# A change to a kernel

A Trainium2 kernel in raw Bass. Each change is traced through the code before it is run; then its result is given, and at the end why.

## The inputs

From the reference program:

~~~python
kernel_name = 'mk_conv_preact_d1_conv_nhwc256_de0d3d'
~~~

The reference program's inputs, by name, type and shape:

~~~text
x: float32 [4, 64, 64, 256]
L0_conv_coarse: float32 [4, 32, 32, 256]
L0_conv_attend_w: float32 [256, 256]
L0_conv_select_w: float32 [256, 256]
L0_conv_offset_w: float32 [512, 512]
L0_conv_om_w: float32 [3, 3, 512, 216]
L0_conv_om_b: float32 [216]
L0_conv_dcn_w: float32 [3, 3, 256, 256]
L0_conv_dcn_b: float32 [256]
~~~

## The kernel

This version passes the check below. Parts that the changes do not touch are left out, as marked.

~~~python
import concourse.bass as bass
from concourse import mybir
from contextlib import ExitStack
B, H, W, C = 4, 64, 64, 256
HC = H // 2
NG, NK = 8, 9
GK = NG * NK
NOM = 3 * GK
OMC = NOM // 2
CH = C // 128
HP = H + 2
CP = HC + 2
WIN = 8
WQ = WIN * WIN
LIMIT = 5.0
PADLO = 3
NWIN = 5
PADC = 42
SB = 8
NS = B * SB
ST = H * B // 4
SI = H // 4
# ... lines 23 to 34 left out
NT = 9
UNITS = 4
GH = NG // 2
def pad_rows(e, coarse, cpad, padded):
    hi = PADLO + HC
    for b in range(B):
        e.dma_start(cpad[b, PADLO:hi, PADLO:hi, :], coarse[b]).then_inc(padded, 16)
    for edge, rows in ((coarse[:, 0:1], cpad[:, 0:PADLO]), (coarse[:, HC - 1:HC], cpad[:, hi:PADC])):
        e.dma_start(rows[:, :, PADLO:hi, :].rearrange("b y x c -> b y (x c)"),
                    edge.rearrange("b y x c -> b y (x c)").broadcast_to([B, rows.shape[1], HC * C])).then_inc(padded, 16)
def pad_columns(e, cpad, rows_padded, padded):
    hi = PADLO + HC
    e.wait_ge(rows_padded, 16 * (B + 2))
    rows = cpad.rearrange("b y x c -> (b y) x c")
    for src, first, end in ((PADLO, 0, PADLO), (hi - 1, hi, PADC)):
        e.dma_start(rows[:, first:end, :], rows[:, src:src + 1, :].broadcast_to([B * PADC, end - first, C])
                    ).then_inc(padded, 16)
def statistics_and_weights(nc, x, attend_w, om_w, offset_w, ident_d, gmean_d, wf, wc, scale, shift):
    NT = 4
    NBUF = 4
    with ExitStack() as ctx:
        sb = lambda name, shape, dt=f32: ctx.enter_context(nc.sbuf_tensor(name, shape, dt))
        sem = lambda name: ctx.enter_context(nc.semaphore(name))
        ident = sb("ident0", [128, 128])
# ... lines 59 to 62 left out
        omw = sb("omw", [128, NK, NT, NOM])
# ... lines 64 to 69 left out
        bank = lambda name: ctx.enter_context(nc.psum_tensor(name, [128, 512], f32))
        wps = [bank(f"wps{i}") for i in range(2)]
        xps = [bank(f"xps{i}") for i in range(4)]
        small = bank("small")
        consts, w_loaded, omw_loaded = sem("consts"), sem("w_loaded"), sem("omw_loaded")
        x_loaded = [sem(f"x_loaded{i}") for i in range(NBUF)]
        turned, turned_out, merged, merged_out, w_hi = (
            sem(n) for n in ("turned", "turned_out", "merged", "merged_out", "w_hi"))
        row_sums = sem("row_sums")
        x_turned, counted = sem("x_turned"), sem("counted")
        chain, gm_done, gv_done, sd_done, att_done, gate_done = (
            sem(n) for n in ("chain", "gm_done", "gv_done", "sd_done", "att_done", "gate_done"))
# ... lines 82 to 88 stand in the diff
        FIRST_MID = len(products)
        products += [(h, mid[:, j - 1, dx], 0.5, [w_[:, h, j, dx] for w_ in wf])
                     for j in (1, 2) for h in range(CH) for dx in range(3)]
        PER = -(-len(products) // (NS // NBUF - 1))
        @block.sync
        def _(sp):
            sp.dma_start(ident[:], ident_d).then_inc(w_loaded, 16)
            sp.dma_start(ow[:], offset_w.rearrange("(i p) m -> p i m", p=128)).then_inc(w_loaded, 16)
            for n in range(NBUF):
                sp.dma_start(chunk[n][:], x_v[n]).then_inc(x_loaded[n], 16)
            sp.dma_start(omw[:], om_w.rearrange("u v (m p) o -> p (u v) m o", p=128)).then_inc(omw_loaded, 16)
            sp.dma_start(gmean[:], gmean_d).then_inc(consts, 16)
            sp.dma_start(att[:], attend_w.rearrange("(h p) f -> p h f", p=128)).then_inc(consts, 16)
# ... lines 102 to 106 left out
        def turn_weights(pe):
            pe.wait_ge(w_loaded, 32)
            for m in range(NT):
# ... lines 110 to 114 left out
                last.then_inc(turned, 1)
        def merge(pe, n):
# ... lines 117 to 119 left out
            rows, taps, _, _ = products[n]
# ... lines 121 to 130 left out
        def _(pe):
# ... lines 132 to 162 left out
        def _(act):
# ... lines 164 to 168 left out
        def _(pool):
            row = lambda dy: omw[:, 3 * dy:3 * dy + 3]
# ... lines 171 to 177 left out
        def _(dve):
            def count(g):
                for h in range(CH):
                    dve.wait_ge(x_turned, 2 * g + h + 1)
                    nc.vector.bn_stats(st[:, h, g // SB, g % SB, :], xps[2 * (g % 2) + h][:]).then_inc(counted, 1)
            def split(n):
                _, _, factor, parts = products[n]
                dve.wait_ge(merged, n + 1)
                made = wps[n % 2][:, 0:NOM]
                nc.vector.tensor_scalar(parts[0], made, factor, None, ALU.mult).then_inc(w_hi, 1)
                dve.wait_ge(w_hi, n + 1)
                nc.vector.scalar_tensor_tensor(out=parts[1], in0=made, scalar=factor, in1=parts[0].bitcast(f32),
                                               op0=ALU.mult, op1=ALU.subtract).then_inc(merged_out, 1)
            for m in range(NT):
                dve.wait_ge(turned, m + 1)
# ... lines 193 to 201 left out
            def link(ins, n):
                ins.then_inc(chain, 1)
# ... lines 204 to 215 left out
            link(nc.vector.tensor_scalar(flat(var), small[:, 8:16], GN_EPS, None, ALU.add), 6)
            dve.wait_ge(sd_done, 1)
            link(nc.vector.reciprocal(rstd[:], sd[:]), 7)
            link(nc.vector.tensor_tensor(mfine[:], dev[:], rstd[:], ALU.mult), 8)
            dve.wait_ge(gate_done, 1)
            link(nc.vector.scalar_tensor_tensor(out=flat(scale), in0=flat(gate), scalar=1.0, in1=flat(rstd),
                                                op0=ALU.add, op1=ALU.mult), 9)
            link(nc.vector.scalar_tensor_tensor(out=flat(shift), in0=flat(mg), scalar=-1.0, in1=flat(scale),
# ... lines 224 to 236 stand in the diff
        r = sb("r", [128, CH, 512])
# ... lines 238 to 264 stand in the diff
            end = c + NG
            if c // OMC == (end - 1) // OMC:
                return [(c, 0, NG)]
            return [(c, 0, OMC - c), (OMC, OMC - c, end - OMC)]
        def stored_before(b, n):
            own = (n - n % 2) // 2
            return 16 * (STORES * b + 8 * own + (3 if n % 2 == 0 and own else 0))
        def product(j):
            return conv[j // 2][0:OMC, 256 * (j % 2):256 * (j % 2) + 256]
        def w(e, sm, v):
            if not isinstance(v, int) or v > 0:
# ... lines 276 to 281 stand in the diff
            batch(0)
            between()
            with e.Fori(1, B - 1) as b:
                batch(b)
            batch(B - 1)
        block = ctx.enter_context(nc.Block())
        @block.sync
# ... lines 289 to 298 stand in the diff
                    at, step = (2 * k + t, 2 * NK) if t < 2 else (2 * GK + k, NK)
                    for c, first, m in bias_pieces(TAPC * k + NG * t):
                        src = bass.AP(tensor=om_b.tensor, offset=at + step * first, ap=[[step, m], [1, 1]])
                        sp.dma_start(omb[c % OMC:c % OMC + m, c // OMC:c // OMC + 1], src).then_inc(s["biased"], 16)
            def store_offsets(b, n):
                i = n % 2
                if known(b * SB + n):
                    w(sp, "omT_done", 2 * (b * SB + n + 1))
                    image = om_d[bass.ds(b, 1)].rearrange("o c y x -> (o c) y x")
                    def put(channels, y, x, part, o, own_rows, own_cols):
                        sp.dma_start(image[channels, y, x], omT[i][part, o, own_rows, own_cols]).then_inc(om_stored[i], 16)
                    def at(k, m=1):
                        c = TAPC * k
                        return slice(c, c + TAPC * m), slice(c % OMC, c % OMC + TAPC * m), c // OMC
                    rows, everything = slice(1 + 8 * n, 9 + 8 * n), slice(0, 8)
                    first, last = slice(0, 1), slice(W - 1, W)
# ... lines 315 to 317 left out
                    with nc.allow_non_contiguous_dma(reason="edge columns"):
# ... lines 319 to 322 left out
                        if n in (0, SB - 1):
                            own, beyond = (slice(0, 1), slice(0, 1)) if n == 0 else (slice(7, 8), slice(H + 1, H + 2))
                            here, there = (0, 6) if n == 0 else (6, 0)
                            src, dst = at(here, 3), at(there, 3)
                            put(dst[0], beyond, slice(1, W + 1), src[1], src[2], own, slice(0, W))
                            west, east = at(here), at(here + 2)
                            put(at(there + 2)[0], beyond, left, west[1], west[2], own, first)
                            put(at(there)[0], beyond, right, east[1], east[2], own, last)
            def batch(b):
                for n in range(SB):
# ... lines 333 to 341 stand in the diff
            for i in range(2):
                sp.wait_ge(om_stored[i], 16 * B * STORES)
        @block.tensor
        def _(pe):
            def turn_x(g, i):
                if known(g):
                    pe.wait_ge(x_ready[i % 2], 8 * (g - i % 2) + 16)
                    for h in range(CH):
                        w(pe, "r_done", 2 * (g - 1) + h + 1)
                        for t in range(4):
# ... lines 352 to 364 stand in the diff
                    w(pe, "xn_done", g + 1)
                    for fo in range(CH):
                        for h in range(CH):
                            last = nc.tensor.matmul(cal[fo][:], sel[:, h, 128 * fo:128 * fo + 128], xn[:, h, :],
# ... lines 369 to 389 stand in the diff
                for j in range(4):
                    k = 0
                    for wp, ip in PARTS:
                        for h in range(CH):
                            for dx in range(3):
                                last = nc.tensor.matmul(product(j), wf[wp][:, h, j, dx, OMC * o:OMC * (o + 1)],
                                                        fine[i % 2][ip][:, j, h, :, dx:dx + W],
                                                        start=(k == 0), stop=(k == 17))
# ... lines 398 to 435 stand in the diff
                        w(act, "x_turned", 2 * g + h + 1)
                        w(act, "r_done", 2 * (g - 1) + h + 1)
                        nc.scalar.copy(xs[:, h, :], cal[h][:]).then_inc(s["xs_done"], 1)
            def keep_slab(g, i):
                if known(g):
                    w(act, "mixed", 4 * (g - 1))
                    for fo in range(CH):
                        w(act, "cal_done", 2 * g + fo + 1)
                        nc.scalar.copy(slab[i % 2][:, fo, 1:9, 1:W + 1],
                                       cal[fo][:].rearrange("p (y x) -> p y x", y=8)).then_inc(s["slab_done"], 1)
            def keep_fine(g, i):
                if known(g):
                    w(act, "conv_done", 2 * (g - 1))
# ... lines 449 to 493 stand in the diff
                    pool.dma_start(r_d.rearrange("(h p) x -> p h x", p=128)[:, :, bass.ds(RPAD + 512 * g, 512)], r[:]
                                   ).then_inc(r_stored, 16)
            store_r(0, 0)
            store_r(1, 1)
            def batch(b):
                for n in range(SB):
                    g = b * SB + n
                    store_r(g + 2, n + 2)
            loop(pool, batch)
            pool.wait_ge(r_stored, 16 * NS)
        @block.vector
        def _(dve):
            def normalise(g, i, b):
                if known(g):
                    w(dve, "xs_done", 2 * (g + 1))
                    for h in range(CH):
# ... lines 510 to 545 stand in the diff
                    for fo in range(CH):
                        w(dve, "slab_done", 2 * g + fo + 1)
                        nc.vector.tensor_tensor(r[:, fo, :], cal[fo][:], xs[:, fo, :], ALU.add).then_inc(s["r_done"], 1)
            def halo(g, i):
                if known(g):
                    n = i % SB
                    own, before = slab[i % 2], slab[(i - 1) % 2]
                    if n == 0:
                        last = nc.vector.memset(own[:, :, 0, :], 0.0)
# ... lines 555 to 559 left out
                    last.then_inc(s["halo_done"], 1)
            def mix_rows(g, i):
                if known(g):
# ... lines 563 to 565 left out
                    def second_part(j):
                        w(dve, "fine_hi", 4 * g + j + 1)
                        nc.vector.tensor_tensor(fine[i % 2][1][:, j], mix[j % 2][:], fine[i % 2][0][:, j].bitcast(f32),
                                                ALU.subtract).then_inc(s["fine_lo"], 1)
                    for j, (a, op, b2) in enumerate(operands):
                        w(dve, "fine_lo", 4 * g + j - 1)
                        nc.vector.tensor_tensor(mix[j % 2][:], d(a), d(b2), op).then_inc(s["mixed"], 1)
                        if j > 0:
                            second_part(j - 1)
                    second_part(3)
            def rows_before(n):
                p = 4 * n % NRING
                return ((0, p, 1), (1, p, 3)) if n == 0 else ((0, NRING - 1, 1), (1, 0, 3)) if p == 0 else ((0, p - 1, 4),)
            def rows_after(n):
# ... lines 580 to 590 stand in the diff
                         ((0, 3.0, before), (0, 1.0, before)),
                         ((1, 1.0, before), (1, 1.0, after)),
                         ((2, 1.0, after), (2, 3.0, after)))
                for k, pair in enumerate(terms):
                    w(dve, "part_term", TERMS * g + k)
                    for t, (dy, factor, rows) in enumerate(pair):
                        for at, place, m in rows:
                            add_to = pr(t, at, m) if k > 0 else zr((0, 2)[t], place, m)
                            last = nc.vector.scalar_tensor_tensor(out=pr(t, at, m), in0=zr(dy, place, m), scalar=factor,
                                                                  in1=add_to, op0=ALU.mult, op1=ALU.add)
                    last.then_inc(s["part_term"], 1)
                w(dve, "part_term", TERMS * (g + 1))
                if n in (0, SB - 1):
# ... lines 604 to 609 stand in the diff
                    nc.vector.tensor_reduce(ext[:, :, bass.ds(g, 1)], omT[i % 2][:].rearrange("p o y x -> p o (y x)"),
# ... lines 611 to 648 stand in the diff
                    mix_rows(g + 1, n + 1)
                    normalise(g + 3, n + 3, b + (n + 3) // SB)
                    farthest(g - 1, n - 1)
                    add_products(b, n, 1)
            loop(dve, batch)
            farthest(NS - 1, SB - 1)
# ... lines 655 to 661 stand in the diff
            dve.wait_ge(s["flagged"], 3)
            nc.vector.tensor_scalar(flag[:], worst[:], LIMIT, None, ALU.is_gt).then_inc(s["flagged"], 1)
def sample_and_project(nc, cpad, om_d, r_d, dcn_w, dcn_b, ident_d, coords_d, flag, out):
    ctx = ExitStack()
    with ctx:
        sb = lambda name, shape, dt=f32: ctx.enter_context(nc.sbuf_tensor(name, shape, dt))
        sem = lambda name: ctx.enter_context(nc.semaphore(name))
        ident = sb("ident2", [128, 128])
# ... lines 670 to 673 left out
        bias = sb("bias", [128, CH])
# ... lines 675 to 678 left out
        lo = sb("lo", [128, 2, 2, GK])
        hi = om[:].rearrange("p x c -> p (x c)")[:, 0:4 * GK].rearrange("p (t x k) -> p t x k", t=2, x=2)
# ... lines 681 to 695 left out
        bank = lambda name: ctx.enter_context(nc.psum_tensor(name, [128, 512], f32))
        tb = [bank(f"tb{i}") for i in range(2)]
# ... lines 698 to 700 left out
        consts, tabled, const_set = (sem(n) for n in ("consts2", "tabled", "const_set"))
        wd_loaded = [sem(f"wd_loaded{h}") for h in range(CH)]
# ... lines 703 to 711 left out
        def keep_tables(dve):
            at = 0
            for table, rows in ((base_y, ST), (ctr_y, ST), (base_x, 2), (ctr_x, 2), (ctr_all, NWIN)):
                flat = table[:].rearrange("p a b -> p (a b)")
# ... lines 716 to 733 left out
        def load_offsets(e, s, shifted, signal):
            at = (s // SI) * ((NOM * HP - SI * 4) * HP) + s * (4 * HP)
            if not isinstance(at, int):
                at = e.snap(at)
            for k in range(NK):
                dy, dx = (k // 3 - 1, k % 3 - 1) if shifted else (0, 0)
                c = TAPC * (k % 5)
                for hx in range(2):
                    src = bass.AP(tensor=om_d.tensor,
# ... lines 743 to 798 left out
        PER = 3 * GH
        def tap_products(q, b, d, u):
            shape = [128, PER, WIN, WIN]
            first = GK // 2 * u + PER * d
# ... lines 803 to 810 left out
        def copy_batch(e, half, i, b):
            dst, src = wtT[half][:, 4 * i:4 * i + 4, :], tb[b][:].rearrange("p (i c) -> p i c", i=4)
            return nc.scalar.copy(dst, src) if e == "act" else nc.vector.tensor_copy(dst, src)
        THIRDS = ((0, 3), (3, 6), (6, 8))
# ... lines 815 to 817 left out
        def sample_blocks(half, v, window):
            for j in range(*THIRDS[v]):
                at = 4 * (j - THIRDS[v][0])
                for u in range(2):
                    for c in range(GH):
                        part = slice(WQ * u, WQ * (u + 1))
# ... lines 824 to 830 left out
        def turn_result(q, m):
            for c2 in range(-(-m // 128)):
                for fo in range(CH):
                    n, at = min(128, m), 256 * c2 + 128 * fo
# ... lines 835 to 840 left out
        def fast():
# ... lines 842 to 845 left out
            BASED, CLEARED = 16, 5
            FIRST_RUNS_AT, THIRD_RUN_AT = 1, 4
            def w(e, name, v):
                wait(e, sems[name], v)
            def h(e, name, v):
                hold(e, sems[name], v)
            def known(v, least, end):
                return not isinstance(v, int) or least <= v < end
# ... lines 854 to 997 left out
                g.memset(val[:, :, 0:3, 0:2, 1:W + 1], 0.0).then_inc(sems["cleared"], 1)
                g.memset(val[:, :, 3:6, 1, 1:W + 1], 0.0).then_inc(sems["cleared"], 1)
                for side_col in (0, W + 1):
                    g.memset(val[:, :, :, :, side_col], 0.0).then_inc(sems["cleared"], 1)
                g.memset(rt[:], 0.0).then_inc(sems["cleared"], 1)
# ... lines 1003 to 1110 left out
                            tap_products(2 * p + hx, hx, d, u).then_inc(sems["products"], 1)
# ... lines 1112 to 1171 left out
            def pe_fast(pe):
                todo = [(dy, half, dx, fo) for dy in (2, 1, 0) for half in range(CH) for dx in range(3) for fo in range(CH)]
                EACH = len(todo) // 2
# ... lines 1175 to 1232 left out
                            turn_result(p, m).then_inc(sems["turned"], 1)
# ... lines 1234 to 1247 left out
            def w(e, name, v):
                wait(e, sems[name], v)
# ... lines 1250 to 1308 left out
                                        tap_products(0, 0, d, u).then_inc(sems["products"], 1)
# ... lines 1310 to 1354 left out
                    turn_result(0, 256).then_inc(sems["turned"], 1)
# ... lines 1356 to 1389 left out
def conv_preact(nc, x, coarse, attend_w, select_w, offset_w, om_w, om_b, dcn_w, dcn_b, ident, gmean, coords, out):
    cpad = nc.dram_tensor("cpad", [B, PADC, PADC, C], f32, kind="Internal").ap()
    om_d = nc.dram_tensor("om_d", [B, NOM, HP, HP], f32, kind="Internal").ap()
    r_d = nc.dram_tensor("r_d", [CH * 128, RPAD + NPX], f32, kind="Internal").ap()
    with nc.sbuf_tensor("flag", [1, 1], i32) as flag:
        with ExitStack() as ctx:
            wf, wc = ([ctx.enter_context(nc.sbuf_tensor(f"{name}{q}", [128, CH, rows, 3, NOM], f32r)) for q in range(2)]
# ... lines 1397 to 1433 left out
~~~

## The check

Each version is built for the chip and then run in the instruction-level simulator with its race detector on. The run must end, and the outputs must be finite and agree with the reference within bounds. A version can fail by a data race, a semaphore race, a deadlock, NaN or inf, wrong values, a read of memory that it has not written, or a refusal by the build. The simulator fills memory that was never written with NaN and refuses most reads of bytes that still belong to an earlier tile.

## Change 1, to the kernel above

~~~diff
--- before.py
+++ after.py
@@ -82,7 +82,7 @@
         block = ctx.enter_context(nc.Block())
         x_v = x.rearrange("b h w c -> (b h w) c").rearrange("(n t p) c -> n p t c", p=128, t=4)
         flat = lambda t: t[:].rearrange("p h b -> p (h b)")
-        products = [(CH + h, omw[:, 3 * dy + dx], 0.5, [w_[:, h, dy, dx] for w_ in wc])
+        products = [(CH + h, omw[:, 3 * dy + dx], 0.125, [w_[:, h, dy, dx] for w_ in wc])
                     for h in range(CH) for dy in range(3) for dx in range(3)]
         products += [(h, omw[:, 6 * (j // 3) + dx], 1.0, [w_[:, h, j, dx] for w_ in wf])
                      for j in (0, 3) for h in range(CH) for dx in range(3)]
@@ -224,13 +224,15 @@
                                                 op0=ALU.mult, op1=ALU.mult), 10)
 def offsets_and_calibration(nc, x, coarse, select_w, om_b, ident_d, cpad, wf, wc, scale, shift, om_d, r_d, flag):
     NRING, TERMS = 16, 5
+    VW = W + 4
+    NU = B * HC // 8
     with ExitStack() as ctx:
         sb = lambda name, shape, dt=f32: ctx.enter_context(nc.sbuf_tensor(name, shape, dt))
         sem = lambda name: ctx.enter_context(nc.semaphore(name))
         ident = sb("ident1", [128, 128])
         sel = sb("sel", [128, CH, C])
         omb = sb("omb", [OMC, 2])
-        omb4 = sb("omb4", [OMC, 2])
+        omb32 = sb("omb32", [OMC, 2])
         chunk = [sb(f"xchunk{i}", [128, 4, C]) for i in range(2)]
         xs = sb("xs", [128, CH, 512])
         xn = sb("xn", [128, CH, 512])
@@ -238,27 +240,32 @@
         slab = [sb(f"slab{i}", [128, CH, 10, HP]) for i in range(2)]
         mix = [sb(f"mix{i}", [128, CH, 4, HP]) for i in range(2)]
         fine = [[sb(f"fine{i}_{q}", [128, 4, CH, 4, HP], f32r) for q in range(2)] for i in range(2)]
-        cs = [sb(f"cs{i}", [128, C]) for i in range(2)]
-        cT = sb("cT", [128, CH, 4, CP])
-        ux = sb("ux", [128, CH, 4, W])
-        up = [[sb(f"up{i}_{q}", [128, CH, 4, HP], f32r) for q in range(2)] for i in range(2)]
-        z = sb("z", [OMC, 3, 2, NRING, W])
-        part = sb("part", [OMC, 2, 2, 4, W])
+        cs = sb("cs", [128, 2, C])
+        cT = [[sb(f"cT{i}_{q}", [128, CH, 8, CP + 2], f32r) for q in range(2)] for i in range(2)]
+        z = sb("z", [OMC, 3, 2, NRING, VW])
+        rim = sb("rim", [OMC, 6, 2, B * HC + 1])
+        part = sb("part", [OMC, 2, 2, 4, VW])
         omT = [sb(f"omT{i}", [OMC, 2, 8, W]) for i in range(2)]
         ext = sb("ext", [OMC, 2, NS])
         far = sb("far", [OMC, 2])
         row = sb("row", [1, NOM])
         worst = sb("worst", [1, 1])
         bank = lambda name: ctx.enter_context(nc.psum_tensor(name, [128, 512], f32))
-        conv, zb, cal, tb = ([bank(f"{n}{i}") for i in range(2)] for n in ("conv", "zb", "cal", "turned"))
+        conv, cal = ([bank(f"{n}{i}") for i in range(2)] for n in ("conv", "cal"))
+        zb = [bank(f"zb{i}") for i in range(3)]
+        tb = bank("turned")
         names = ("consts cleared quartered rows_padded padded x_turned xs_done xn_done cal_done slab_done r_done "
-                 "halo_done mixed fine_hi fine_lo c_turned cT_done cT_edged ux_near ux_done up_hi_done up_done z_done "
-                 "z_out part_term edged conv_done conv_added omT_done ext_done flag_T flagged biased").split()
+                 "halo_done mixed fine_hi fine_lo c_turned c_hi c_lo rim_loaded rim_turned rim_hi rim_lo z_done "
+                 "z_out fixed part_term edged smoothed conv_done conv_added omT_done ext_done flag_T flagged "
+                 "biased").split()
         s = {n: sem(n) for n in names}
-        x_ready, c_ready, om_stored = ([sem(f"{n}{i}") for i in range(2)] for n in ("x_ready", "c_ready", "om_stored"))
-        r_stored = sem("r_stored")
+        x_ready, om_stored = ([sem(f"{n}{i}") for i in range(2)] for n in ("x_ready", "om_stored"))
+        r_stored, c_ready = sem("r_stored"), sem("c_ready")
         x_v = x.rearrange("b h w c -> (b h w) c").rearrange("(n t p) c -> n p t c", p=128, t=4)
-        c_v = coarse.rearrange("b h w c -> (b h w) c").rearrange("(n p) c -> n p c", p=128)
+        c_px = coarse.rearrange("b h w c -> (b h w) c")
+        rim_raw = mix[1][:].rearrange("p h y x -> p (h y x)")[:, 0:2 * C].rearrange("p (e c) -> p e c", e=2)
+        rim_c = [fine[1][q][:].rearrange("p j h y x -> p (j h y x)")[:, 0:2 * C].rearrange("p (h e n) -> p h e n", h=CH, e=2)
+                 for q in range(2)]
         BEHIND = 4
         STORES = SB // 2 * 8 + 3
         def bias_pieces(c):
@@ -276,6 +283,11 @@
                 e.wait_ge(s[sm] if isinstance(sm, str) else sm, v)
         def known(g):
             return not isinstance(g, int) or 0 <= g < NS
+        def unit_known(u):
+            return not isinstance(u, int) or 0 <= u < NU
+        def unit_rows(i):
+            return ((0, 1, 8),) if i % 2 == 0 else ((0, 9, 7), (7, 0, 1))
+        RIMS, GROUPS, CLEARED = 12, 12, 7
         def upto(g):
             return min(g, NS) if isinstance(g, int) else g
         def loop(e, batch, between=lambda: None):
@@ -289,10 +301,20 @@
         def _(sp):
             def load(g, i):
                 sp.dma_start(chunk[i][:], x_v[bass.ds(g, 1)].rearrange("o p t c -> (o p) t c")).then_inc(x_ready[i], 16)
-                sp.dma_start(cs[i][:], c_v[bass.ds(g, 1)].rearrange("o p c -> (o p) c")).then_inc(c_ready[i], 16)
+            def load_coarse(u):
+                if unit_known(u):
+                    w(sp, "c_turned", u + 1)
+                    first = HC * (8 * u + 1)
+                    for t in range(2):
+                        m = 96 if t == 1 and isinstance(u, int) and u == NU - 1 else 128
+                        sp.dma_start(cs[0:m, t], c_px[bass.ds(first + 128 * t, m)]).then_inc(c_ready, 16)
+            sp.dma_start(cs[0:HC, 0], c_px[0:HC]).then_inc(c_ready, 16)
+            sp.dma_start(ident[:], ident_d).then_inc(s["consts"], 16)
+            columns = coarse.rearrange("b h w c -> (b h) w c")
+            for e in range(2):
+                sp.dma_start(rim_raw[:, e], columns[:, (HC - 1) * e]).then_inc(s["rim_loaded"], 16)
             load(0, 0)
             load(1, 1)
-            sp.dma_start(ident[:], ident_d).then_inc(s["consts"], 16)
             sp.dma_start(sel[:], select_w.rearrange("(h p) f -> p h f", p=128)).then_inc(s["consts"], 16)
             with nc.allow_non_contiguous_dma(reason="216 bias values, once"):
                 for k, t in ((k, t) for k in range(NK) for t in range(3)):
@@ -333,9 +355,12 @@
                     g = b * SB + n
                     if known(g + 2):
                         w(sp, "x_turned", 2 * (g + 1))
-                        w(sp, "c_turned", g + 1)
                         load(g + 2, n % 2)
+                    if n % 2 == 0:
+                        load_coarse(b * (SB // 2) + n // 2 + 2)
                     store_offsets(b + (n - BEHIND) // SB, (n - BEHIND) % SB)
+            load_coarse(0)
+            load_coarse(1)
             loop(sp, batch)
             for n in range(BEHIND):
                 store_offsets(B - 1, SB - BEHIND + n)
@@ -352,13 +377,27 @@
                             last = nc.tensor.transpose(cal[h][:, 128 * t:128 * t + 128],
                                                        chunk[i % 2][:, t, 128 * h:128 * h + 128], ident[:])
                         last.then_inc(s["x_turned"], 1)
-            def turn_coarse(g, i):
-                if known(g):
-                    pe.wait_ge(c_ready[i % 2], 8 * (g - i % 2) + 16)
-                    w(pe, "cT_done", g)
+            def turn_first_row():
+                pe.wait_ge(c_ready, 16)
+                for h in range(CH):
+                    last = nc.tensor.transpose(tb[:, 256 * h:256 * h + HC], cs[0:HC, 0, 128 * h:128 * h + 128],
+                                               ident[0:HC, 0:HC])
+                last.then_inc(s["c_turned"], 1)
+            def turn_rims():
+                w(pe, "rim_loaded", 32)
+                for h in range(CH):
+                    for e in range(2):
+                        last = nc.tensor.transpose(zb[0][:, 256 * h + 128 * e:256 * h + 128 * e + 128],
+                                                   rim_raw[:, e, 128 * h:128 * h + 128], ident[:])
+                last.then_inc(s["rim_turned"], 1)
+            def turn_coarse(u):
+                if unit_known(u):
+                    pe.wait_ge(c_ready, 32 * u + 48)
+                    w(pe, "c_lo", u + 1)
                     for h in range(CH):
-                        last = nc.tensor.transpose(tb[0][:, 128 * h:128 * h + 128],
-                                                   cs[i % 2][:, 128 * h:128 * h + 128], ident[:])
+                        for t in range(2):
+                            last = nc.tensor.transpose(tb[:, 256 * h + 128 * t:256 * h + 128 * t + 128],
+                                                       cs[:, t, 128 * h:128 * h + 128], ident[:])
                     last.then_inc(s["c_turned"], 1)
             def calibrate(g, i):
                 if known(g):
@@ -369,21 +408,37 @@
                                                     start=(h == 0), stop=(h == CH - 1))
                         last.then_inc(s["cal_done"], 1)
             PARTS = ((0, 0), (0, 1), (1, 0))
-            def coarse_products(g, i, o):
-                if known(g):
-                    w(pe, "up_done", g + 1)
-                    for dy in range(3):
-                        q = 3 * o + dy
-                        w(pe, "z_out", 6 * g + q - 1)
-                        k = 0
-                        for wp, ip in PARTS:
-                            for h in range(CH):
-                                for dx in range(3):
-                                    last = nc.tensor.matmul(
-                                        zb[q % 2][0:OMC, 0:256], wc[wp][:, h, dy, dx, OMC * o:OMC * (o + 1)],
-                                        up[i % 2][ip][:, h, :, dx:dx + W], start=(k == 0), stop=(k == 17))
-                                    k += 1
-                        last.then_inc(s["z_done"], 1)
+            ODD, EVEN = (0, 2), (1,)
+            def rim_products():
+                w(pe, "rim_lo", 1)
+                for q, (o, dy, e) in enumerate((o, dy, e) for o in range(2) for dy in range(3) for e in range(2)):
+                    w(pe, "z_out", q - 1)
+                    pairs = [(wp, ip, h) for wp, ip in PARTS for h in range(CH)]
+                    for wp, ip, h in pairs:
+                        last = nc.tensor.matmul(zb[1 + q % 2][0:OMC, 0:128], wc[wp][:, h, dy, 2 * e, OMC * o:OMC * (o + 1)],
+                                                rim_c[ip][:, h, e], start=((wp, ip, h) == pairs[0]),
+                                                stop=((wp, ip, h) == pairs[-1]))
+                    last.then_inc(s["z_done"], 1)
+            def coarse_group(u, i, o, dy):
+                m = 1 if isinstance(u, int) and u < 0 else 8
+                for t, taps in enumerate((ODD, EVEN)):
+                    q = 6 * o + 2 * dy + t
+                    cols = CP
+                    bank = zb[q % 3]
+                    w(pe, "z_out", RIMS + GROUPS * (u + 1) + q - 2)
+                    terms = [(wp, ip, h, dx) for wp, ip in PARTS for h in range(CH) for dx in taps]
+                    for k, (wp, ip, h, dx) in enumerate(terms):
+                        first = dx // 2 if t == 0 else 0
+                        last = nc.tensor.matmul(bank[0:OMC, 0:m * cols].rearrange("p (y x) -> p y x", y=m),
+                                                wc[wp][:, h, dy, dx, OMC * o:OMC * (o + 1)],
+                                                cT[i % 2][ip][:, h, 0:m, first:first + cols],
+                                                start=(k == 0), stop=(k == len(terms) - 1))
+                    last.then_inc(s["z_done"], 1)
+            def coarse_groups(u, i, o, dys):
+                if unit_known(u):
+                    w(pe, "c_lo", u + 2)
+                    for dy in dys:
+                        coarse_group(u, i, o, dy)
             def convolve(g, i, o):
                 w(pe, "fine_lo", 4 * (g + 1))
                 w(pe, "omT_done", 2 * g + o)
@@ -398,38 +453,45 @@
                                 k += 1
                 last.then_inc(s["conv_done"], 1)
             pe.wait_ge(s["consts"], 16 * 2)
-            pe.wait_ge(s["cleared"], 6)
+            pe.wait_ge(s["cleared"], CLEARED)
+            turn_first_row()
+            turn_rims()
             turn_x(0, 0)
-            turn_coarse(0, 0)
             calibrate(0, 0)
             turn_x(1, 1)
-            turn_coarse(1, 1)
-            coarse_products(0, 0, 0)
+            rim_products()
+            w(pe, "c_lo", 1)
             calibrate(1, 1)
-            coarse_products(0, 0, 1)
+            for o in range(2):
+                for dy in range(3):
+                    coarse_group(-1, 1, o, dy)
+                if o == 0:
+                    turn_coarse(0)
             turn_x(2, 2)
-            turn_coarse(2, 2)
             for o in range(2):
-                coarse_products(1, 1, o)
+                coarse_groups(0, 0, o, range(3))
+            turn_coarse(1)
             def batch(b):
                 for n in range(SB):
                     g = b * SB + n
-                    turn_coarse(g + 3, n + 3)
+                    unit, i = b * (SB // 2) + n // 2 + 1, n // 2 + 1
+                    if n % 2 == 1:
+                        turn_coarse(unit + 1)
                     calibrate(g + 2, n + 2)
                     convolve(g, n, 0)
-                    coarse_products(g + 2, n + 2, 0)
+                    coarse_groups(unit, i, n % 2, range(0, 2))
                     turn_x(g + 3, n + 3)
                     convolve(g, n, 1)
-                    coarse_products(g + 2, n + 2, 1)
+                    coarse_groups(unit, i, n % 2, range(2, 3))
             loop(pe, batch)
             pe.wait_ge(s["flagged"], 1)
             for o in range(2):
-                last = nc.tensor.transpose(tb[0][0:1, OMC * o:OMC * (o + 1)], far[:, o:o + 1], ident[0:OMC, 0:OMC])
+                last = nc.tensor.transpose(tb[0:1, OMC * o:OMC * (o + 1)], far[:, o:o + 1], ident[0:OMC, 0:OMC])
             last.then_inc(s["flag_T"], 1)
         @block.scalar
         def _(act):
             act.wait_ge(s["biased"], 16 * (3 * NK + 1))
-            nc.scalar.mul(omb4[:], omb[:], 0.25).then_inc(s["quartered"], 1)
+            nc.scalar.mul(omb32[:], omb[:], 1.0 / 32).then_inc(s["quartered"], 1)
             def keep_x(g, i):
                 if known(g):
                     for h in range(CH):
@@ -449,45 +511,84 @@
                     for j in range(4):
                         w(act, "mixed", 4 * g + j + 1)
                         nc.scalar.copy(fine[i % 2][0][:, j], mix[j % 2][:]).then_inc(s["fine_hi"], 1)
-            def keep_z(g, i, o):
-                if known(g):
-                    w(act, "part_term", TERMS * (g - 2))
-                    for dy in range(3):
-                        q = 3 * o + dy
-                        w(act, "z_done", 6 * g + q + 1)
-                        dst = z[:, dy, o, 4 * (i % 4):4 * (i % 4) + 4, :].rearrange("p y x -> p (y x)")
+            def split_rims():
+                w(act, "rim_turned", 1)
+                nc.scalar.mul(rim_c[0].rearrange("p h e n -> p (h e n)"), zb[0][:], -4.0).then_inc(s["rim_hi"], 1)
+            def keep_rims():
+                for q in range(RIMS):
+                    w(act, "z_done", q + 1)
+                    nc.scalar.copy(rim[:, q // 2, q % 2, 0:B * HC], zb[1 + q % 2][0:OMC, 0:128]).then_inc(s["z_out"], 1)
+            def split_coarse(u, i):
+                if unit_known(u) or u == -1:
+                    m = 1 if isinstance(u, int) and u < 0 else 8
+                    src = tb[:].rearrange("p (h y x) -> p h y x", h=CH, y=8)[:, :, 0:m]
+                    w(act, "c_turned", u + 2)
+                    w(act, "z_done", RIMS + GROUPS * u if not isinstance(u, int) or u > 0 else 0)
+                    hi = cT[i % 2][0][:, :, 0:m]
+                    nc.scalar.copy(hi[:, :, :, 1:HC + 1], src).then_inc(s["c_hi"], 1)
+                    nc.scalar.copy(hi[:, :, :, 0:CP:CP - 1], src[:, :, :, 0:HC:HC - 1]).then_inc(s["c_hi"], 1)
+            def keep_group(u, i, o, dy):
+                rows = ((0, 0, 1),) if isinstance(u, int) and u < 0 else unit_rows(i)
+                m = sum(r[2] for r in rows)
+                for t in range(2):
+                    q = 6 * o + 2 * dy + t
+                    cols = CP
+                    w(act, "z_done", RIMS + GROUPS * (u + 1) + q + 1)
+                    made = zb[q % 3][0:OMC, 0:m * cols].rearrange("p (y x) -> p y x", y=m)
+                    for first, place, k in rows:
+                        dst = z[:, dy, o, place:place + k, 1 - t:1 - t + 2 * cols - 1:2]
+                        src = made[:, first:first + k]
                         if dy == 1:
-                            ins = nc.scalar.activation(dst, zb[q % 2][0:OMC, 0:256], ACT.Identity, bias=omb4[:, o:o + 1])
+                            ins = nc.scalar.activation(dst, src, ACT.Identity, bias=omb32[:, o:o + 1])
                         else:
-                            ins = nc.scalar.copy(dst, zb[q % 2][0:OMC, 0:256])
-                        ins.then_inc(s["z_out"], 1)
-            act.wait_ge(s["cleared"], 6)
+                            ins = nc.scalar.copy(dst, src)
+                    ins.then_inc(s["z_out"], 1)
+            def keep_groups(u, i, o, dys, read=0, edged=0):
+                if unit_known(u):
+                    w(act, "part_term", TERMS * read)
+                    w(act, "edged", edged)
+                    for dy in dys:
+                        keep_group(u, i, o, dy)
+            act.wait_ge(s["cleared"], CLEARED)
             act.wait_ge(s["quartered"], 1)
+            split_coarse(-1, 1)
+            split_rims()
             keep_x(0, 0)
             keep_slab(0, 0)
             keep_x(1, 1)
-            keep_z(0, 0, 0)
+            keep_rims()
             keep_slab(1, 1)
-            keep_z(0, 0, 1)
+            for o in range(2):
+                for dy in range(3):
+                    keep_group(-1, 1, o, dy)
+                if o == 0:
+                    split_coarse(0, 0)
             keep_x(2, 2)
             pad_rows(act, coarse, cpad, s["rows_padded"])
             keep_fine(0, 0)
             for o in range(2):
-                keep_z(1, 1, o)
+                keep_groups(0, 0, o, range(3))
+            split_coarse(1, 1)
             def batch(b):
                 for n in range(SB):
                     g = b * SB + n
+                    unit, i = b * (SB // 2) + n // 2 + 1, n // 2 + 1
+                    if n % 2 == 1:
+                        split_coarse(unit + 1, i + 1)
                     keep_slab(g + 2, n + 2)
-                    keep_z(g + 2, n + 2, 0)
+                    keep_groups(unit, i, n % 2, range(0, 2), g - n % 2 + 1, 2 * b + 1 if n == 0 else 0)
                     keep_x(g + 3, n + 3)
                     keep_fine(g + 1, n + 1)
-                    keep_z(g + 2, n + 2, 1)
+                    keep_groups(unit, i, n % 2, range(2, 3))
             loop(act, batch, lambda: pad_columns(act, cpad, s["rows_padded"], s["padded"]))
             act.wait_ge(s["padded"], 16 * 2)
         @block.gpsimd
         def _(pool):
-            for t in slab + [t for pair in up for t in pair]:
-                nc.gpsimd.memset(t[:].bitcast(f32), 0.0).then_inc(s["cleared"], 1)
+            for t in slab:
+                nc.gpsimd.memset(t[:], 0.0).then_inc(s["cleared"], 1)
+            for t in cT[0] + cT[1]:
+                nc.gpsimd.memset(t[:, :, :, CP:CP + 2].bitcast(f32), 0.0).then_inc(s["cleared"], 1)
+            nc.gpsimd.memset(rim[:, :, :, B * HC], 0.0).then_inc(s["cleared"], 1)
             def store_r(g, i):
                 if known(g):
                     w(pool, "r_done", 2 * (g + 1))
@@ -510,36 +611,31 @@
                         last = nc.vector.tensor_scalar(xn[:, h, :], xs[:, h, :], scale[:, h, bass.ds(b, 1)],
                                                        shift[:, h, bass.ds(b, 1)], ALU.mult, ALU.add)
                     last.then_inc(s["xn_done"], 1)
-            def upsample_columns(g, i):
-                if known(g):
-                    w(dve, "c_turned", g + 1)
-                    w(dve, "ux_done", g)
-                    nc.vector.tensor_copy(cT[:, :, :, 1:HC + 1],
-                                          tb[0][:, 0:256].rearrange("p (h y x) -> p h y x", h=CH, y=4)
-                                          ).then_inc(s["cT_done"], 1)
-                    w(dve, "cT_done", g + 1)
-                    rows = cT[:].rearrange("p h y x -> p (h y) x")
-                    nc.vector.tensor_copy(rows[:, :, 0:1], rows[:, :, 1:2])
-                    nc.vector.tensor_copy(rows[:, :, CP - 1:CP], rows[:, :, CP - 2:CP - 1]).then_inc(s["cT_edged"], 1)
-                    uxv = ux[:].rearrange("p h y (x t) -> p (h y) t x", t=2)
-                    w(dve, "up_done", g)
-                    for t in range(2):
-                        last = nc.vector.tensor_scalar(uxv[:, :, t, :], rows[:, :, 1:HC + 1], 0.75, None, ALU.mult)
-                    last.then_inc(s["ux_near"], 1)
-                    w(dve, "ux_near", g + 1)
-                    w(dve, "cT_edged", g + 1)
-                    for t in range(2):
-                        last = nc.vector.scalar_tensor_tensor(out=uxv[:, :, t, :], in0=rows[:, :, 2 * t:2 * t + HC], scalar=0.25,
-                                                              in1=uxv[:, :, t, :], op0=ALU.mult, op1=ALU.add)
-                    last.then_inc(s["ux_done"], 1)
-                    w(dve, "ux_done", g + 1)
-                    w(dve, "z_done", 6 * (g - 1))
-                    inner = lambda t: t[:].rearrange("p h y x -> p (h y) x")[:, :, 1:W + 1]
-                    hi, lo = up[i % 2]
-                    src = ux[:].rearrange("p h y x -> p (h y) x")
-                    nc.vector.tensor_copy(inner(hi), src).then_inc(s["up_hi_done"], 1)
-                    w(dve, "up_hi_done", g + 1)
-                    nc.vector.tensor_tensor(inner(lo), src, inner(hi).bitcast(f32), ALU.subtract).then_inc(s["up_done"], 1)
+            def rest_of_rims():
+                w(dve, "rim_hi", 1)
+                flat = lambda q: rim_c[q].rearrange("p h e n -> p (h e n)")
+                nc.vector.scalar_tensor_tensor(out=flat(1), in0=zb[0][:], scalar=-4.0, in1=flat(0).bitcast(f32),
+                                               op0=ALU.mult, op1=ALU.subtract).then_inc(s["rim_lo"], 1)
+            def rest_of_coarse(u, i):
+                if unit_known(u) or u == -1:
+                    m = 1 if isinstance(u, int) and u < 0 else 8
+                    src = tb[:].rearrange("p (h y x) -> p h y x", h=CH, y=8)[:, :, 0:m]
+                    hi, lo = (t[:, :, 0:m] for t in cT[i % 2])
+                    w(dve, "c_hi", 2 * (u + 2))
+                    w(dve, "z_done", RIMS + GROUPS * u if not isinstance(u, int) or u > 0 else 0)
+                    for to, at in ((slice(1, HC + 1), slice(0, HC)), (slice(0, CP, CP - 1), slice(0, HC, HC - 1))):
+                        last = nc.vector.tensor_tensor(lo[:, :, :, to], src[:, :, :, at], hi[:, :, :, to].bitcast(f32),
+                                                       ALU.subtract)
+                    last.then_inc(s["c_lo"], 1)
+            def fix_rims(u, i):
+                w(dve, "z_out", RIMS + GROUPS * (u + 2))
+                rows = ((0, 0, 1),) if isinstance(u, int) and u < 0 else unit_rows(i)
+                at = 8 * u + 1 if not isinstance(u, int) or u >= 0 else 0
+                for first, place, k in rows:
+                    ends = z[:].rearrange("p d o y x -> p (d o) y x")[:, :, place:place + k, 0:W + 3:W + 2]
+                    own = rim[:, :, :, bass.ds(at + first, k)].rearrange("p q e y -> p q y e")
+                    last = nc.vector.tensor_tensor(ends, ends, own, ALU.add)
+                last.then_inc(s["fixed"], 1)
             def add_x(g, i):
                 if known(g):
                     w(dve, r_stored, 16 * g)
@@ -580,11 +676,12 @@
                 p = 4 * n % NRING
                 return ((0, p + 1, 3), (3, p + 3, 1)) if n == SB - 1 else \
                     ((0, p + 1, 3), (3, 0, 1)) if p == NRING - 4 else ((0, p + 1, 4),)
-            def upsample_rows(g, n):
+            def upsample_rows(b, n):
+                g = b * SB + n
                 here, before, after = ((0, 4 * n % NRING, 4),), rows_before(n), rows_after(n)
                 zr = lambda dy, at, k: z[:, dy, :, at:at + k, :].rearrange("p o y x -> p o (y x)")
                 pr = lambda t, at, k: part[:, t, :, at:at + k, :].rearrange("p o y x -> p o (y x)")
-                w(dve, "z_out", 6 * upto(g + 2))
+                w(dve, "fixed", b * (SB // 2) + n // 2 + 2)
                 w(dve, "omT_done", 2 * g)
                 terms = (((1, 3.0, here), (1, 3.0, here)),
                          ((2, 3.0, here), (0, 3.0, here)),
@@ -604,6 +701,18 @@
                     t, dy, at, place = (0, 0, 0, 0) if n == 0 else (1, 2, 3, NRING - 1)
                     nc.vector.scalar_tensor_tensor(out=pr(t, at, 1), in0=zr(dy, place, 1), scalar=-4.0, in1=pr(t, at, 1),
                                                    op0=ALU.mult, op1=ALU.add).then_inc(s["edged"], 1)
+            def smooth_columns(b, n):
+                g = b * SB + n
+                w(dve, "part_term", TERMS * (g + 1))
+                if n in (0, SB - 1):
+                    w(dve, "edged", 2 * b + (1 if n == 0 else 2))
+                rows = part[:].rearrange("p t o y x -> p (t o y) x")
+                for k in range(3):
+                    if k:
+                        w(dve, "smoothed", 3 * g + k)
+                    m = W + 2 - k
+                    nc.vector.tensor_tensor(rows[:, :, 0:m], rows[:, :, 0:m], rows[:, :, 1:m + 1], ALU.add
+                                            ).then_inc(s["smoothed"], 1)
             def farthest(g, i):
                 if known(g):
                     w(dve, "omT_done", 2 * (g + 1))
@@ -611,38 +720,44 @@
                                             axis=AX.X, op=ALU.max, apply_absolute_value=True).then_inc(s["ext_done"], 1)
             def add_products(b, n, o):
                 g = b * SB + n
-                even, odd = (part[:, t, o].rearrange("p y x -> p (y x)") for t in range(2))
+                even, odd = (part[:, t, o, :, 0:W] for t in range(2))
+                made = lambda j: product(j).rearrange("p (y x) -> p y x", y=4)
                 w(dve, "conv_done", 2 * g + o + 1)
-                w(dve, "part_term", TERMS * (g + 1))
-                if n in (0, SB - 1):
-                    w(dve, "edged", 2 * b + (1 if n == 0 else 2))
-                nc.vector.tensor_tensor(even, even, product(0), ALU.add)
-                nc.vector.tensor_tensor(odd, odd, product(1), ALU.add).then_inc(s["conv_added"], 1)
+                w(dve, "smoothed", 3 * (g + 1))
+                nc.vector.tensor_tensor(even, even, made(0), ALU.add)
+                nc.vector.tensor_tensor(odd, odd, made(1), ALU.add).then_inc(s["conv_added"], 1)
                 w(dve, "conv_added", 4 * g + 2 * o + 1)
-                nc.vector.tensor_tensor(even, even, product(1), ALU.add)
-                nc.vector.tensor_tensor(odd, odd, product(2), ALU.subtract).then_inc(s["conv_added"], 1)
+                nc.vector.tensor_tensor(even, even, made(1), ALU.add)
+                nc.vector.tensor_tensor(odd, odd, made(2), ALU.subtract).then_inc(s["conv_added"], 1)
                 w(dve, "conv_added", 4 * g + 2 * o + 2)
                 w(dve, om_stored[n % 2], stored_before(b, n))
                 w(dve, "ext_done", g - 1)
                 for t, j, op in ((0, 2, ALU.add), (1, 3, ALU.subtract)):
                     last = nc.vector.tensor_tensor(
-                        omT[n % 2][:, o].rearrange("p (y t) x -> p t y x", t=2)[:, t], part[:, t, o],
-                        product(j).rearrange("p (y x) -> p y x", y=4), op)
+                        omT[n % 2][:, o].rearrange("p (y t) x -> p t y x", t=2)[:, t], (even, odd)[t], made(j), op)
                 last.then_inc(s["omT_done"], 1)
-            dve.wait_ge(s["cleared"], 6)
+            dve.wait_ge(s["cleared"], CLEARED)
+            rest_of_coarse(-1, 1)
+            rest_of_rims()
             for g in range(2):
                 normalise(g, g, 0)
-                upsample_columns(g, g)
                 add_x(g, g)
                 halo(g, g)
+            rest_of_coarse(0, 0)
+            fix_rims(-1, 1)
             normalise(2, 2, 0)
+            w(dve, "rim_turned", 1)
             mix_rows(0, 0)
-            upsample_columns(2, 2)
+            rest_of_coarse(1, 1)
             def batch(b):
                 for n in range(SB):
                     g = b * SB + n
-                    upsample_rows(g, n)
-                    upsample_columns(g + 3, n + 3)
+                    if n % 2 == 0:
+                        fix_rims(b * (SB // 2) + n // 2, n // 2)
+                    upsample_rows(b, n)
+                    smooth_columns(b, n)
+                    if n % 2 == 1:
+                        rest_of_coarse(b * (SB // 2) + (n + 3) // 2, (n + 3) // 2)
                     add_x(g + 2, n + 2)
                     halo(g + 2, n + 2)
                     add_products(b, n, 0)
@@ -655,7 +770,7 @@
             dve.wait_ge(s["ext_done"], NS)
             nc.vector.tensor_reduce(far[:], ext[:], axis=AX.X, op=ALU.max).then_inc(s["flagged"], 1)
             dve.wait_ge(s["flag_T"], 1)
-            nc.vector.tensor_copy(row[:], tb[0][0:1, 0:NOM]).then_inc(s["flagged"], 1)
+            nc.vector.tensor_copy(row[:], tb[0:1, 0:NOM]).then_inc(s["flagged"], 1)
             dve.wait_ge(s["flagged"], 2)
             nc.vector.tensor_reduce(worst[:], row[:].rearrange("p (k c) -> p k c", k=NK)[:, :, 0:2 * NG], axis=AX.XY, op=ALU.max
                                     ).then_inc(s["flagged"], 1)
~~~

### Trace

1. Hunks in order.
- `products` factor 0.5 becomes 0.125.
- `VW`=68 and `NU`=16 are added. `omb4` becomes `omb32`. `cs` becomes one [128,2,C] buffer, `cT` becomes two hi/lo pairs, and `ux` and `up` go. `z` and `part` widen to 68, and `rim` is new. PSUM is now conv×2, cal×2, zb×3, tb×1. `c_ready` is one semaphore. `rim_raw` lies in mix[1] and `rim_c` in fine[1].
- SP: `load_coarse`, rim loads.
- PE: `turn_first_row`, `turn_rims`, `turn_coarse`, `rim_products`, `coarse_group`.
- ACT: `split_rims`, `keep_rims`, `split_coarse`, `keep_group`. Pool: 7 memsets.
- DVE: `rest_of_*`, `fix_rims`, `smooth_columns`, changed `upsample_rows` and `add_products`.

2. Space. New tensors against old: cT 9216 + z 26112 + rim 6192 + part 4352 = 45872 bytes, where cT+ux+up+z+part took 40256. With wf/wc (72576, taking 4 and 3 rows) and the other printed buffers, the sum is about 201.5 KB. The Trainium skill (SBUF) gives about 208 KiB usable, or 212992 bytes, so it fits by about 11 KB. PSUM has 2+2+3+1 = 8 banks, exactly full. The largest output of `coarse_group`, 8×34 = 272 fp32, is inside one bank.

3. Scale. Is 0.125 consistent? Columns were scaled 0.75/0.25 in `ux`; now three additions of neighbours give 1,3,3,1, four times larger, so 0.5/4 = 0.125. The bias is added at every z position (both parities, dy==1), column sum 8, row sum 4: 32/32 = 1. It agrees.

4. Column geometry. z index p stands for x' = p−2. EVEN: `1-t`=0, p = 0,2..66 from cT[0:34] with dx=1. ODD: p = 1,3..67; dx=0 reads cT[0:34], dx=2 reads cT[1:35]. Column 34 is cleared by the memset of `CP:CP + 2`. All 68 columns of z are written. `smooth_columns` uses m = 66, 65, 64 and reads at most index 66, so y[x] = z[x]+3z[x+1]+3z[x+2]+z[x+3]. This is the bilinear kernel with replicated edges.

5. Coarse loads. `c_ready`: first row 16, then 32 per unit. `load_coarse(u)` waits `c_turned` ≥ u+1, so two units are never in flight together; PE waits 32u+48, the complete count (48, 80, ... 528). For u=15 the second half loads 96 partitions; the other 32 keep unit 14's finite data. No intermediate DMA count is relied upon.

6. tb and cT. `turn_coarse(u)` waits `c_lo` ≥ u+1, after both ACT copies (`c_hi` 2(u+1)) and DVE's subtraction. Rewriting cT waits `z_done` 12+12u: for u=1 that is 24, exactly units rims and −1 finished. For u=0 cT[0] is new. ACT and DVE read tb one after the other through `c_hi`.

7. zb. Rims alternate banks 1 and 2, waiting `z_out` ≥ q−1. The unit −1 groups wait 10, 11, 12, 13...: q=0 uses bank 0, whose last reader is `rest_of_rims`, covered by `rim_lo`; q=1 needs rim 10 copied (11); q=2 needs rim 11 copied (12); q=3 needs group 0 copied (13). Since 12 is a multiple of 3 this continues over units.

8. z ring. At (b,n), unit 4b+n//2+1 overwrites rows up to 8(unit−1) = 4(g−n%2). The last term reader is block g−n%2, and the wait is `TERMS * (g - n % 2 + 1)`. The edge read of slot 0 at n=0 is met by `edged` ≥ 2b+1, and slot 15 by the next batch's wait. `fixed` reaches 17 at the end and the last wait is 12+3+2 = 17.

9. Deadlock over the prologue? PE: first row, rims, x0, calibrate 0, x1, rim products, calibrate 1, unit −1 with `turn_coarse(0)` midway, x2, unit 0, `turn_coarse(1)`. ACT follows the same sequence. DVE's `normalise(1)` needs `keep_x(1)`, which precedes `keep_rims`; `rest_of_coarse(0)` needs `split_coarse(0)`, which comes after the o=0 groups. `mix_rows(0, 0)` needs x2 kept, and ACT reaches that before `keep_fine`. SP's `load_coarse(1)` waits `c_turned` 2, reached before x2 is needed. Batch trips n=0 and n=1 have their waits produced by earlier work: `c_turned` 3, `c_lo` 3, `part_term` 5. No cycle appears.

10. Aliases. mix[1] is rewritten only after `w(dve, "rim_turned", 1)`. fine[1] is rewritten by ACT after `keep_rims` waited for `z_done` 12, so its matmul readers are finished.

11. Zero padding. With replicated edges, y[0] has a wrong dx=0 contribution of 4·w0·c[0]. `rim_c` holds −4c, multiplied by `wc[wp][:, h, dy, 2 * e, ...]`. It is added at z columns `0:W + 3:W + 2`, which are 0 and 66; these enter only y[0] and y[63], each with weight 1. The columns are right. Is the channel/tap index right as well?

12. Writer: `enumerate((o, dy, e) for o in range(2) for dy in range(3) for e in range(2))`, so q = 6o+2dy+e, and `rim[:, q // 2, q % 2, 0:B * HC]` puts (o,dy) at index 3o+dy. Reader: `own = rim[:, :, :, ...]` in that order, added to `z[:].rearrange("p d o y x -> p (d o) y x")`. z is declared `[OMC, 3, 2, NRING, VW]` and written as `z[:, dy, o, ...]`, so its flattened index is 2dy+o.

13. Both lists by hand. z indices 0..5: (dy,o) = (0,0),(0,1),(1,0),(1,1),(2,0),(2,1). rim indices 0..5: (0,0),(1,0),(2,0),(0,1),(1,1),(2,1). Indices 0 and 5 match. z(0,1) receives the rim for (1,0); z(1,0) receives (2,0); z(1,1) receives (0,1); z(2,0) receives (1,1). Both have extent 6, so no shape check notices. Nothing later permutes rim or z: `zr(dy, ...)` indexes dy directly and keeps o in place.

14. Effect. In every image row, columns 0 and 63 of nearly all 216 offset/mask channels lose the right edge correction and gain that of another tap row or of another half of the channels. All values stay finite. They flow into om_d, then into sampling positions and masks, at two of 64 columns throughout.

15. Weighing: synchronisation, space and bounds close on the printed lines. The permuted rim index is certain on every schedule and yields finite, wrong offsets at the left and right edges. The only doubt is whether the bounds tolerate errors on 1/32 of the pixels, which is unlikely. The forecast is wrong values.

Verdict before the run: it gives wrong values (chance of passing: 5 in 100).

### Result

The version deadlocked.

~~~text
DeadlockException: Deadlock detected!
simulate(): machine quiescent with 46 timeline(s) still parked — deadlock:
  core 0 I-1302: parked on SemWait { wait: SyncWait { sync_type: semaphore, id: 136, ant_name: Some("c_turned"), wait_mode: sem_ge_imm, wait_value: Some(5), wait_reg: None }, receive_overhead_ns: 0 }
  core 0 I-3031: parked on SemWait { wait: SyncWait { sync_type: semaphore, id: 151, ant_name: Some("omT_done"), wait_mode: sem_ge_imm, wait_value: Some(5), wait_reg: None }, receive_overhead_ns: 29 }
~~~

## Trying a fix

Two timelines of 46 are printed. `omT_done` 5 fits only the tensor queue in `convolve` at g=2, o=1. `c_turned` 5 fits sync's `load_coarse(4)` at n=4, or ACT's `split_coarse(3)`. `add_products(0, 2, 0)` must precede count 5, and it waits `om_stored[0]` ≥ 176, the stores of block 0. Sync issues these at n=4, behind the added `load_coarse(4)`. That waits for `turn_coarse(3)`, which the tensor queue reaches at n=3, after the parked `convolve`. A repair must issue the stores that free block n-2 before waiting for trip n-1; swapping the two calls does so without dropping a guard on `cs`. Steps 12 and 13 found a second fault, confirmed here: `rim` is filled as 3o+dy and read as 2dy+o. Reordering the loops of `rim_products` mends it.

~~~diff
--- before.py
+++ after.py
@@ -357,7 +357,7 @@
                         w(sp, "x_turned", 2 * (g + 1))
                         load(g + 2, n % 2)
+                    store_offsets(b + (n - BEHIND) // SB, (n - BEHIND) % SB)
                     if n % 2 == 0:
                         load_coarse(b * (SB // 2) + n // 2 + 2)
-                    store_offsets(b + (n - BEHIND) // SB, (n - BEHIND) % SB)
             load_coarse(0)
             load_coarse(1)
@@ -412,5 +412,5 @@
             def rim_products():
                 w(pe, "rim_lo", 1)
-                for q, (o, dy, e) in enumerate((o, dy, e) for o in range(2) for dy in range(3) for e in range(2)):
+                for q, (o, dy, e) in enumerate((o, dy, e) for dy in range(3) for o in range(2) for e in range(2)):
                     w(pe, "z_out", q - 1)
                     pairs = [(wp, ip, h) for wp, ip in PARTS for h in range(CH)]
~~~

At even n sync now stores block n-4 first, so DVE can finish block n-2, the tensor queue reaches trip n-1, and its `turn_coarse` frees the next coarse load. That load still precedes its reader at trip n+1. The rim order becomes 4dy+2o+e, so `q // 2` is 2dy+o and `q % 2` stays e; bank parity and counts are unchanged. No space is added. The remaining risk is a race or value fault beyond block 2, which the deadlock hid. Chance of passing: 84 in 100.

The patched version passed the check.

The run confirms that the two hunks together pass; the patched version was not run on a chip. The swap cures the cycle and keeps every wait and buffer. It gives up the early issue of a coarse load at even n, which now follows the waits of `store_offsets`. Neither hunk ran alone: that the order in `rim_products` is needed to pass rests on steps 12 and 13, not on a run.

## Why change 1 failed

The rule comes from the code: a wait at the head of an in-order queue also holds back the stores behind it, so its count must not depend on them. Before the change the wait ahead of the same stores, `w(sp, "c_turned", g + 1)` at g=4, took its fifth count from `turn_coarse(g + 3, n + 3)` in trip n=1, before any stored buffer was wanted back. The Trainium skill's page on hangs lists unsatisfiable semaphore waits as a cause, so a chip would hang too (not run).

The trace in hindsight. Step 9 went wrong. It looked at "Batch trips n=0 and n=1" and closed with "No cycle appears", assuming that later trips behave alike. They do not: `stored_before(0, n)` is 0 for n=0 and n=1 and first positive at n=2, while the first real store is issued at n=4 because of `BEHIND = 4`.

Step 5 quoted the wait `c_turned` ≥ u+1 but asked only whether loads overlap, not which trip of PE supplies the count. Step 15's claim that synchronisation closes is therefore false, and its ranking put a value fault ahead of a hang.

The rim permutation of steps 12 and 13 recounts correctly, and the patched version does not have it. The deadlock came first, so its effect on the check alone was not run.

To carry over. When a prefetch with its own wait shares an in-order queue with delayed stores, run the loop through the first trip that issues a real store and the first that needs a buffer back. For each prefetch wait there, check that its producer does not itself depend on a store queued behind it.
